# A change to a kernel

A Trainium2 kernel in Tile for eight cores. Each change is traced through the code before it is run; then its result is given, and at the end why.

## The reference

~~~python
import numpy as np
import jax
import jax.numpy as jnp
def _softmax(x, axis=-1):
    return jax.nn.softmax(x, axis=axis)
def _gelu(x):
    return jax.nn.gelu(x, approximate=True)
def _silu(x):
    return jax.nn.silu(x)
def _sigmoid(x):
    return jax.nn.sigmoid(x)
def _layernorm(x, axis=-1, eps=1e-05):
    m = jnp.mean(x, axis=axis, keepdims=True)
    v = jnp.var(x, axis=axis, keepdims=True)
    return (x - m) / jnp.sqrt(v + eps)
def _scatter_add(tgt, idx, src, axis=0):
    return tgt.at[idx].add(src)
def _segment_sum(src, seg, n):
    return jax.ops.segment_sum(src, seg, n)
kernel_name = 'mk_adaln_d1_jaxref_r8_377d10'
def setup_float32(seed: int=0):
    np.random.seed(seed)
    _w = jnp.asarray
    def _L0_attn_setup():
        import jax, jax.numpy as jnp
        import numpy as np
        B, T, C = (4, 512, 128)
        key = jax.random.key(0)
        x = jax.random.normal(key, (B, T, C), dtype=jnp.float32)
        return {'x': x}
    _L0_attn_in = _L0_attn_setup()
    def _L0_ffn_setup():
        import jax, jax.numpy as jnp
        import numpy as np
        B, SEQ, D, E, F = (4, 128, 128, 8, 512)
        CAPACITY = 2
        key = jax.random.key(0)
        ks = jax.random.split(key, 8)
        x = jax.random.normal(ks[0], (B, SEQ, D), jnp.float32)
        gate_weight = jax.random.normal(ks[1], (E, D), jnp.float32) * 0.006
        W1 = jax.random.normal(ks[2], (E, D, F), jnp.float32) * (1.0 / np.sqrt(D))
        b1 = jnp.zeros((E, F), jnp.float32)
        W2 = jax.random.normal(ks[3], (E, F, D), jnp.float32) * (1.0 / np.sqrt(F))
        b2 = jnp.zeros((E, D), jnp.float32)
        Ws1 = jax.random.normal(ks[4], (D, F), jnp.float32) * (1.0 / np.sqrt(D))
        bs1 = jnp.zeros((F,), jnp.float32)
        Ws2 = jax.random.normal(ks[5], (F, D), jnp.float32) * (1.0 / np.sqrt(F))
        bs2 = jnp.zeros((D,), jnp.float32)
        return {'x': x, 'gate_weight': gate_weight, 'W1': W1, 'b1': b1, 'W2': W2, 'b2': b2, 'Ws1': Ws1, 'bs1': bs1, 'Ws2': Ws2, 'bs2': bs2}
    _L0_ffn_in = _L0_ffn_setup()
    _L0_c = _w((lambda *s: np.random.randn(*s).astype(np.float32) * 0.05)(2, 128))
    _L0_wmod = _w((lambda *s: np.random.randn(*s).astype(np.float32) * 0.05)(128, 6 * 128) * 128 ** (-0.5))
    _d = {'L0_attn_x': _L0_attn_in['x'], 'L0_ffn_gate_weight': _L0_ffn_in['gate_weight'], 'L0_ffn_W1': _L0_ffn_in['W1'], 'L0_ffn_b1': _L0_ffn_in['b1'], 'L0_ffn_W2': _L0_ffn_in['W2'], 'L0_ffn_b2': _L0_ffn_in['b2'], 'L0_ffn_Ws1': _L0_ffn_in['Ws1'], 'L0_ffn_bs1': _L0_ffn_in['bs1'], 'L0_ffn_Ws2': _L0_ffn_in['Ws2'], 'L0_ffn_bs2': _L0_ffn_in['bs2'], 'L0_c': _L0_c, 'L0_wmod': _L0_wmod}
    _x0 = _d['L0_attn_x']
    _d['L0_attn_x'] = jax.random.normal(jax.random.fold_in(jax.random.key(0), 1), (2, 2048, 128), dtype=_x0.dtype)
    del _x0
    return _d
def reference_float32(L0_attn_x, L0_ffn_gate_weight, L0_ffn_W1, L0_ffn_b1, L0_ffn_W2, L0_ffn_b2, L0_ffn_Ws1, L0_ffn_bs1, L0_ffn_Ws2, L0_ffn_bs2, L0_c, L0_wmod):
    def _L0_attn_ref(x):
        import jax, jax.numpy as jnp
        import numpy as np
        B, T, C = (4, 512, 128)
        t = x.shape[1]
        tril = jnp.tril(jnp.ones((t, t), dtype=x.dtype))
        wei = jnp.where(tril == 0, -jnp.inf, jnp.zeros((t, t), dtype=x.dtype))
        wei = jax.nn.softmax(wei, axis=-1)
        out = jnp.einsum('ts,bsc->btc', wei, x)
        return out
    def _L0_ffn_ref(x, gate_weight, W1, b1, W2, b2, Ws1, bs1, Ws2, bs2):
        import jax, jax.numpy as jnp
        import numpy as np
        B, SEQ, D, E, F = (4, 128, 128, 8, 512)
        CAPACITY = 2
        Bb, s, Dd = x.shape
        Ee = gate_weight.shape[0]
        xf = x.reshape(-1, Dd)
        S = xf.shape[0]
        logits = xf @ gate_weight.T
        scores = jax.nn.softmax(logits, axis=-1).T
        k = S * CAPACITY
        vals, idx = jax.lax.top_k(scores.reshape(-1), k)
        eidx = idx // S
        tidx = idx % S
        gate = jnp.zeros((Ee, S), x.dtype).at[eidx, tidx].add(vals)
        h = jax.nn.gelu(jnp.einsum('sd,edf->esf', xf, W1) + b1[:, None, :], approximate=True)
        y = jnp.einsum('esf,efd->esd', h, W2) + b2[:, None, :]
        out = jnp.einsum('es,esd->sd', gate, y)
        shared = jax.nn.gelu(xf @ Ws1 + bs1, approximate=True) @ Ws2 + bs2
        out = out + shared
        return out.reshape(Bb, s, Dd)
    x = L0_attn_x
    mod = (_silu(L0_c) @ L0_wmod).reshape(L0_c.shape[0], 6, 1, -1)
    sa, ca, ga, sb, cb, gb = (mod[:, 0], mod[:, 1], mod[:, 2], mod[:, 3], mod[:, 4], mod[:, 5])
    ga = (2 * (ga >= 0) - 1) * jnp.maximum(jnp.abs(ga), 0.25)
    gb = (2 * (gb >= 0) - 1) * jnp.maximum(jnp.abs(gb), 0.25)
    h = _layernorm(x, axis=-1) * (1 + ca) + sa
    x = x + ga * _L0_attn_ref(h)
    h = _layernorm(x, axis=-1) * (1 + cb) + sb
    x = x + gb * _L0_ffn_ref(h, L0_ffn_gate_weight, L0_ffn_W1, L0_ffn_b1, L0_ffn_W2, L0_ffn_b2, L0_ffn_Ws1, L0_ffn_bs1, L0_ffn_Ws2, L0_ffn_bs2)
    return x
_drawn_inputs = setup_float32
def setup_float32(seed=0):
    import zlib
    import numpy as np
    out = dict(_drawn_inputs(seed))
    spreads = {'L0_ffn_b1': (0.0, 2.0),
     'L0_ffn_b2': (0.0, 0.8),
     'L0_ffn_bs1': (0.0, 0.515),
     'L0_ffn_bs2': (0.0, 0.34)}
    factors = {}
    for name, (base, spread) in spreads.items():
        noise = np.random.default_rng([zlib.crc32(name.encode()), seed]).standard_normal(out[name].shape)
        drawn = base * np.exp(spread * noise) if base else spread * noise
        out[name] = jnp.asarray(drawn.astype(out[name].dtype))
    for name, factor in factors.items():
        out[name] = (out[name] * factor).astype(out[name].dtype)
    return out
def setup_inputs():
    return {k: jnp.asarray(v).astype(jnp.bfloat16) for k, v in setup_float32(0).items()}
def reference(**inputs):
    out = reference_float32(**{k: v.astype(jnp.float32) for k, v in inputs.items()})
    return jax.tree.map(lambda v: v.astype(jnp.bfloat16), out)
~~~

## The kernel

This version passes the check below.

~~~python
import numpy as np
import ml_dtypes
from concourse import mybir
import concourse.bass as bass
AF = mybir.ActivationFunctionType
ALU = mybir.AluOpType
AX = mybir.AxisListType
F32 = mybir.dt.float32
BF = mybir.dt.bfloat16
I16 = mybir.dt.int16
T = 512
KTOP = 8192.0
D = 128
E = 8
ALPHA = 0.25
RG = [list(range(8))]
def input_shard_spec():
    return {
        "L0_attn_x": ("core_a", ("core_b", "hbm"), None),
        "L0_c": ("core_a", None),
    }
def _tables():
    bf = ml_dtypes.bfloat16
    p = np.arange(128)
    caus = np.zeros((8, 128, 8, 128), np.float32)
    pref = np.zeros((8, 33, 4, 128), np.float32)
    pref[:, 32] = 1.0
    for r in range(8):
        for j in range(4):
            inv = 1.0 / (512 * (r % 4) + 4 * p + j + 1.0)
            caus[r, :, j, :] = (p[:, None] <= p[None, :]) * inv[None, :]
            caus[r, :, 4 + j, :] = (p[:, None] < p[None, :]) * inv[None, :]
            for s in range(8):
                if s // 4 == r // 4 and s < r:
                    pref[r, s, j, :] = inv
    f32c = np.zeros((128, 196), np.float32)
    f32c[:, :128] = np.eye(128) - 1.0 / 128
    f32c[:, 128:160] = np.repeat(np.eye(32), 4, axis=0)
    f32c[:, 160:192] = np.repeat(np.arange(32)[:, None] > np.arange(32)[None, :], 4, axis=0)
    f32c[:, 192:196] = np.arange(128)[:, None] % 4 == np.arange(4)[None, :]
    cst = np.zeros((128, 520), np.uint16)
    cst[:, :392] = f32c.view(np.uint16)
    cst[:, 392:] = np.eye(128).astype(bf).view(np.uint16)
    return (caus.reshape(8, 128, 1024).astype(bf), pref.reshape(8, 33, 512).astype(bf), cst.view(bf))
def kernel(tc, ins, outs):
    nc = tc.nc
    ET = mybir.EngineType
    caus_np, pref_np, cst_np = _tables()
    caus_d = nc.inline_tensor(caus_np, "tab_caus")
    pref_d = nc.inline_tensor(pref_np, "tab_pref")
    cst_d = nc.inline_tensor(cst_np, "tab_cst")
    with tc.sbuf_pool(name="sb", bufs=1) as sb, tc.sbuf_pool(name="wk", bufs=4) as wk, \
            tc.psum_pool(name="psb", bufs=2) as psb, tc.psum_pool(name="psy", bufs=2) as psy, \
            tc.psum_pool(name="psa", bufs=1) as psa, tc.psum_pool(name="psm", bufs=1) as psm:
        slots = sb.tile([8, 128], BF, name="slots")
        hall = [sb.tile([128, 8, 32], F32, name=f"hall{k}") for k in range(2)]
        every = [sb.tile([128, 8, n * D], BF, name=f"every{k}") for k, n in enumerate((2, 2))]
        with tc.collective(replica_groups=RG, shared_outs=[t[:] for t in (slots, *hall, *every)], sems=6) as cc:
            with tc.manual_schedule(engines={ET.PE, ET.DVE, ET.Activation, ET.SP, ET.Pool}):
                _body(tc, cc, ins, outs, (caus_d, pref_d, cst_d), sb, wk, psb, psy, psa, psm, slots, hall, every)
class _Plan:
    LAT = {"PE": 0.2, "ACT": 0.15, "DVE": 0.13, "Pool": 0.15, "SP": 0.1}
    AHEAD = {"PE": 0.2, "ACT": 0.1, "DVE": 0.3, "Pool": 1.2, "SP": 0.0}
    def __init__(self):
        self.ops = {}
    def add(self, name, eng, dur, prio, fn, deps=(), t0=0.0, tail=0.0):
        assert name not in self.ops
        self.ops[name] = dict(eng=eng, dur=dur, prio=prio, fn=fn, deps=list(deps), t0=t0, tail=tail)
    def run(self):
        left, end, free, order = dict(self.ops), {}, {e: 0.0 for e in self.LAT}, []
        while left:
            best = None
            for eng in self.LAT:
                cand = []
                for n, o in left.items():
                    if o["eng"] == eng and all(d in end for d in o["deps"]):
                        r = o["t0"]
                        for d in o["deps"]:
                            p = self.ops[d]
                            same = p["eng"] == eng and eng in ("PE", "ACT", "Pool") and not p["tail"]
                            r = max(r, end[d] + p["tail"] + (0.0 if same else self.LAT[p["eng"]]))
                        cand.append((max(r, free[eng]), n, o))
                if not cand:
                    continue
                first = min(c[0] for c in cand)
                s, n, o = min((c for c in cand if c[0] <= first + (self.AHEAD[eng] if c[2]["prio"] < 0 else 0.0)),
                              key=lambda c: (c[2]["prio"], c[0]))
                if best is None or s < best[0]:
                    best = (s, n, o)
            s, n, o = best
            end[n] = s + o["dur"]
            free[o["eng"]] = end[n]
            order.append((s, len(order), n))
            del left[n]
        for s, _, n in sorted(order):
            self.ops[n]["fn"]()
        return order
def _after(tc, later, earlier):
    tc.add_manual_dep(later.ins, earlier.ins.name,
                      mybir.DependencyInfo(mybir.DependencyClass.Sync, mybir.DependencyReason.DATA),
                      reason="keep the DMA queues free for the exchange")
def _body(tc, cc, ins, outs, tabs, sb, wk, psb, psy, psa, psm, slots, hall, every):
    nc = tc.nc
    V, S, P, G = nc.vector, nc.scalar, nc.tensor, nc.gpsimd
    x, c, wmod = ins["L0_attn_x"], ins["L0_c"], ins["L0_wmod"]
    caus_d, pref_d, cst_d = tabs
    sem_x, sem_h0, sem_h1, *sem_o = cc.sems
    xt = sb.tile([128, 4, D], BF, name="xt")
    nc.sync.dma_start(out=xt[:], in_=x[0].rearrange("(p j) d -> p j d", j=4))
    cT = sb.tile([128, 1], BF, name="cT")
    nc.scalar.dma_start(out=cT[:], in_=c[:, :].rearrange("o d -> d o"))
    wm = sb.tile([128, 768], BF, name="wm")
    nc.sync.dma_start(out=wm[:], in_=wmod[:, :])
    b1 = sb.tile([128, 9, 512], BF, name="b1")
    b1v = lambda lo, hi: b1[:, lo:hi].rearrange("p e f -> p (e f)").bitcast(F32)
    G.memset(b1v(0, 5), 0.0)
    eps = sb.tile([128, 1], F32, name="eps")
    V.memset(eps[:], 1e-5)
    pre = sb.tile([128, 1], F32, name="pre")
    S.activation(out=pre[:], in_=eps[:], func=AF.Gelu_apprx_tanh)
    ones = sb.tile([128, 512], BF, name="ones")
    V.memset(ones[:], 1.0)
    V.memset(b1v(5, 9), 0.0)
    tiny = sb.tile([128, 1], F32, name="tiny")
    V.memset(tiny[:], 1e-30)
    mhalf = sb.tile([128, 2], F32, name="mhalf")
    V.memset(mhalf[:], -0.5)
    sg8 = sb.tile([33, 128], BF, name="sg8")
    V.memset(sg8[:], 0.0)
    gw = sb.tile([8, D], BF, name="gw")
    cst = sb.tile([128, 520], BF, name="cst")
    nc.sync.dma_start(out=cst[:], in_=cst_d[:, :])
    nc.sync.dma_start(out=gw[:], in_=ins["L0_ffn_gate_weight"][:, :])
    f32c = cst[:, 0:392].bitcast(F32)
    ident = cst[:, 392:520]
    NW = (2, 3, 4)
    w1 = [sb.tile([128, n, 512], BF, name=f"w1_{i}") for i, n in enumerate(NW)]
    w2 = [sb.tile([128, n, 4, D], BF, name=f"w2_{i}") for i, n in enumerate((1, 4, 4))]
    w1x = lambda e: w1[0][:, e] if e < 2 else (w1[1][:, e - 2] if e < 5 else w1[2][:, e - 5])
    w2x = lambda e: w2[0][:, 0] if e == 0 else w2[1 + (e - 1) // 4][:, (e - 1) % 4]
    nc.sync.dma_start(out=w1[0][:, 0, :], in_=ins["L0_ffn_Ws1"][:, :])
    nc.sync.dma_start(out=w1[0][:, 1, :], in_=ins["L0_ffn_W1"][0])
    pid = nc.sync.partition_id()
    caus = sb.tile([128, 1024], BF, name="caus")
    nc.sync.dma_start(out=caus[:], in_=caus_d[bass.ds(pid, 1), :, :].rearrange("o p f -> (o p) f"))
    pref = sb.tile([33, 512], BF, name="pref")
    nc.sync.dma_start(out=pref[:], in_=pref_d[bass.ds(pid, 1), :, :].rearrange("o p f -> (o p) f"))
    nc.sync.dma_start(out=w1[1][:], in_=ins["L0_ffn_W1"][1:4].rearrange("e d f -> d e f"))
    G.dma_start(out=b1[0:1, 0, :], in_=ins["L0_ffn_bs1"][:].unsqueeze(0))
    G.dma_start(out=b1[0:1, 1:9, :], in_=ins["L0_ffn_b1"][:, :].unsqueeze(0))
    iot = sb.tile([128, 32, 4], I16, name="iot")
    G.iota(iot[:], pattern=[[1, 32], [0, 4]], base=0, channel_multiplier=0)
    b2 = sb.tile([33, D], BF, name="b2")
    G.memset(b2[:], 0.0)
    gT = sb.tile([33, 4, 128], BF, name="gT")
    G.memset(gT[:].rearrange("p j t -> p (j t)").bitcast(F32), 0.0)
    G.memset(gT[32:33], 1.0)
    ones32 = sb.tile([128, 128], BF, name="ones32")
    V.memset(ones32[:], 1.0 / (128 * ALPHA))
    onesf = sb.tile([32, 128], F32, name="onesf")
    V.memset(onesf[:], 1.0)
    acc = psa.tile([128, 4, D], F32, name="acc")
    for _ in range(5):
        P.matmul(acc[:], ones[:, 0:128], ones[:], start=True, stop=True)
    st1 = sb.tile([128, 4, 6], F32, name="st1")
    mv1 = sb.tile([128, 4, 2], F32, name="mv1")
    rs1 = sb.tile([128, 2, 4], F32, name="rs1")
    th = sb.tile([128, 1], F32, name="th")
    hc = sb.tile([128, 1], F32, name="hc")
    sil = sb.tile([128, 1], F32, name="sil")
    parts = sb.tile([128, 3], BF, name="parts")
    S.activation(out=th[:], in_=cT[:], func=AF.Tanh, scale=0.5)
    V.bn_stats(out=st1[:, 0], in_=xt[:, 0])
    V.tensor_scalar(out=hc[:], in0=cT[:], scalar1=0.5, scalar2=None, op0=ALU.mult)
    V.scalar_tensor_tensor(out=sil[:], in0=th[:], scalar=1.0, in1=hc[:], op0=ALU.add, op1=ALU.mult)
    V.bn_stats(out=st1[:, 1], in_=xt[:, 1])
    V.tensor_copy(out=parts[:, 0:1], in_=sil[:])
    V.bn_stats(out=st1[:, 2], in_=xt[:, 2])
    V.tensor_tensor(out=parts[:, 1:2], in0=sil[:], in1=parts[:, 0:1], op=ALU.subtract)
    rem = sb.tile([128, 1], F32, name="rem")
    V.tensor_tensor(out=rem[:], in0=sil[:], in1=parts[:, 0:1], op=ALU.subtract)
    V.bn_stats(out=st1[:, 3], in_=xt[:, 3])
    V.tensor_tensor(out=parts[:, 2:3], in0=rem[:], in1=parts[:, 1:2], op=ALU.subtract)
    for j in range(4):
        V.bn_aggr(out=mv1[:, j], in_=st1[:, j])
    S.activation(out=rs1[:, 0], in_=mv1[:, :, 1], func=AF.Sqrt, bias=eps[:], scale=1.0)
    modp = psy.tile([128, 512], F32, name="modp", tag="y")
    for k in range(2):
        P.matmul(modp[:, 0:384], parts[:, k:k + 1].broadcast_to([128, 128]), wm[:, 0:384], start=k == 0, stop=False,
                 skip_group_check=True)
    P.matmul(modp[:, 256:384], parts[:, 2:3].broadcast_to([128, 128]), wm[:, 256:384], start=False, stop=True,
             skip_group_check=True)
    colp = psm.tile([128, 512], F32, name="colp", tag="m")
    for i, base in enumerate((384, 512)):
        for k in range(3):
            P.matmul(colp[:, i:i + 1], wm[:, base:base + 128], parts[:, k:k + 1], start=k == 0, stop=k == 2)
    for k in range(3):
        P.matmul(colp[:, 256:384], parts[:, k:k + 1].broadcast_to([128, 128]), wm[:, 640:768], start=k == 0, stop=k == 2)
    gtp = psy.tile([128, 8], BF, name="gtp", tag="y")
    P.transpose(gtp[:], gw[:], ident[0:8, 0:8])
    gtc = sb.tile([128, 8], F32, name="gtc")
    S.activation(out=gtc[:], in_=gtp[:], func=AF.Copy)
    P.matmul(acc[:], ident, xt[:], start=True, stop=False, skip_group_check=True)
    def busy(pool, tag, n):
        w = pool.tile([128, 512], F32, name="busy", tag=tag)
        for _ in range(n):
            P.matmul(w[:], ones[:, 0:128], ones[:], start=True, stop=True)
    def gain(bank, name, dt):
        g2 = bank[:, 256:384]
        ab = sb.tile([128, 128], F32, name=name + "a")
        S.activation(out=ab[:], in_=g2, func=AF.Abs)
        sg = sb.tile([128, 128], F32, name=name + "s")
        S.activation(out=sg[:], in_=g2, func=AF.Sign, bias=tiny[:])
        g = sb.tile([128, 128], dt, name=name)
        return g, lambda: V.scalar_tensor_tensor(out=g[:], in0=ab[:], scalar=0.25, in1=sg[:], op0=ALU.max, op1=ALU.mult)
    gab, fa = gain(modp, "ga", F32)
    cols = sb.tile([128, 2], F32, name="cols")
    V.reciprocal(out=rs1[:, 1], in_=rs1[:, 0])
    xn = sb.tile([128, 4, D], BF, name="xn")
    totp = psy.tile([128, 512], F32, name="totp", tag="y")
    for j in range(4):
        V.tensor_scalar(out=xn[:, j], in0=xt[:, j], scalar1=mv1[:, j, 0:1], scalar2=rs1[:, 1, j:j + 1],
                        op0=ALU.subtract, op1=ALU.mult)
        P.matmul(totp[0:1, 0:128], ones[:, 0:1], xn[:, j], start=j == 0, stop=j == 3)
        if j == 0:
            V.tensor_scalar(out=cols[:, 0:1], in0=colp[:, 0:1], scalar1=1.0 / (128 * ALPHA), scalar2=None, op0=ALU.mult)
            V.tensor_scalar(out=cols[:, 1:2], in0=colp[:, 1:2], scalar1=1.0, scalar2=None, op0=ALU.add)
            A16 = sb.tile([128, 128], BF, name="A16")
            A32 = sb.tile([128, 128], F32, name="A32")
            G.tensor_scalar(out=A32[:], in0=f32c[:, 0:128], scalar1=cols[:, 1:2], scalar2=cols[:, 0:1], op0=ALU.mult, op1=ALU.add)
            S.activation(out=A16[:], in_=f32c[:, 0:128], func=AF.Identity, scale=cols[:, 1:2], bias=cols[:, 0:1])
    gbb, fb = gain(colp, "gb", BF)
    fa()
    Gr = sb.tile([128, 128], BF, name="Gr")
    V.scalar_tensor_tensor(out=Gr[:], in0=modp[:, 128:256], scalar=1.0, in1=gab[:], op0=ALU.add, op1=ALU.mult)
    tot = sb.tile([1, 128], BF, name="tot")
    totc = V.tensor_copy(out=tot[:], in_=totp[0:1, 0:128])
    cc.remote_dma_broadcast_einops(slots[:], tot[:], remote_sem=sem_x, repeat="R p f -> S (R p) f")
    xg = sb.tile([128, 4, D], BF, name="xg")
    for i in (0, 2):
        V.tensor_tensor(out=xg[:, i:i + 2], in0=xn[:, i:i + 2], in1=Gr[:].unsqueeze(1).broadcast_to([128, 2, 128]), op=ALU.mult)
    V.tensor_tensor(out=sg8[32:33], in0=modp[32:33, 0:128], in1=gab[32:33], op=ALU.mult)
    S.activation(out=pre[:], in_=eps[:], func=AF.Gelu_apprx_tanh)
    late = [nc.sync.dma_start(out=w1[2][:], in_=ins["L0_ffn_W1"][4:8].rearrange("e d f -> d e f")),
            nc.sync.dma_start(out=w2[0][:, 0], in_=ins["L0_ffn_Ws2"][:, :].rearrange("(p c) d -> p c d", c=4)),
            nc.sync.dma_start(out=w2[1][:], in_=ins["L0_ffn_W2"][0:4].rearrange("e (p c) d -> p e c d", c=4)),
            nc.sync.dma_start(out=b2[0:8], in_=ins["L0_ffn_b2"][:, :]),
            nc.sync.dma_start(out=b2[32:33], in_=ins["L0_ffn_bs2"][:].unsqueeze(0)),
            nc.sync.dma_start(out=w2[2][:], in_=ins["L0_ffn_W2"][4:8].rearrange("e (p c) d -> p e c d", c=4))]
    for d in late:
        _after(tc, d, totc)
    w1t = sb.tile([128, 9, 512], BF, name="w1t")
    def transform(e0, n=1, between=lambda: None):
        wp = psb.tile([128, 2, 512], F32, name="wp", tag="big")
        for i in range(n):
            if i:
                between()
            P.matmul(wp[:, i], A16[:], w1x(e0 + i), start=True, stop=False)
            P.matmul(wp[:, i], ones32[:], b1[:, e0 + i], start=False, stop=True)
        return lambda: S.activation(out=w1t[:, e0:e0 + n], in_=wp[:, 0:n], func=AF.Copy)
    transform(0, 2)()
    for i in range(4):
        for j in range(4):
            m = j if i <= j else 4 + j
            P.matmul(acc[:, j], caus[:, m * 128:(m + 1) * 128], xg[:, i], start=False, stop=False, skip_group_check=True)
    gwh = sb.tile([128, 2, 8], BF, name="gwh")
    fb()
    cc.wait_inc(sem_x, 16, acquire=[slots[:]])
    V.tensor_tensor(out=sg8[0:8], in0=slots[:], in1=Gr[0:8], op=ALU.mult)
    for j in range(4):
        P.matmul(acc[:, j], pref[:, j * 128:(j + 1) * 128], sg8[:], start=False, stop=True, skip_group_check=True)
    transform(2, 2)()
    gwp = psm.tile([128, 8], F32, name="gwp", tag="m")
    P.matmul(gwp[:], A32[:], gtc[:], start=True, stop=True)
    transform(4, 2)()
    st2 = sb.tile([128, 4, 6], F32, name="st2")
    mv2 = sb.tile([128, 4, 2], F32, name="mv2")
    rs2 = sb.tile([128, 2, 4], F32, name="rs2")
    z = sb.tile([128, 4, D], BF, name="z")
    zT = sb.tile([128, 4, 128], BF, name="zT")
    zps = [psy.tile([128, 2, 128], BF, name="zp", tag="y") for _ in range(2)]
    for hf in (0, 2):
        for j in (hf, hf + 1):
            V.bn_stats(out=st2[:, j], in_=acc[:, j])
        for j in (hf, hf + 1):
            V.bn_aggr(out=mv2[:, j], in_=st2[:, j])
        V.tensor_scalar(out=rs2[:, 0, hf:hf + 2], in0=mv2[:, hf:hf + 2, 1], scalar1=1e-5, scalar2=None, op0=ALU.add)
        G.tensor_tensor(out=rs2[:, 1, hf:hf + 2], in0=rs2[:, 0, hf:hf + 2], in1=mhalf[:], op=ALU.pow)
    def zrow(j):
        V.tensor_scalar(out=z[:, j], in0=acc[:, j], scalar1=mv2[:, j, 0:1], scalar2=rs2[:, 1, j:j + 1],
                        op0=ALU.subtract, op1=ALU.mult)
    def turn(j):
        P.transpose(zps[j // 2][:, j % 2], z[:, j], ident)
    def lift(hf):
        V.tensor_scalar(out=zT[:, 2 * hf:2 * hf + 2], in0=zps[hf][:], scalar1=ALPHA, scalar2=None, op0=ALU.add)
    for j in range(4):
        zrow(j)
    turn(0)
    evac67 = transform(6, 2, between=lambda: [turn(j) for j in (1, 2, 3)])
    lift(0)
    V.tensor_copy(out=gwh[:, 0], in_=gwp[:])
    V.tensor_tensor(out=gwh[:, 1], in0=gwp[:], in1=gwh[:, 0], op=ALU.subtract)
    lift(1)
    evac67()
    w2g = sb.tile([128, 9, 4, D], BF, name="w2g")
    b2g = sb.tile([33, D], BF, name="b2g")
    plan = _Plan()
    add = plan.add
    zTf = zT[:].rearrange("p j t -> p (j t)")
    w1v = w1t[:].rearrange("d e (p c) -> d e c p", c=4)
    hp_, h_, yp_ = {}, {}, {}
    ys = sb.tile([128, 4, 4, D], BF, name="ys")
    accs = [sb.tile([128, D], F32, name=f"accs{j}") for j in range(4)]
    o = sb.tile([128, 4, D], BF, name="o")
    gate = sb.tile([128, 4, 8], F32, name="gate")
    gate16 = sb.tile([128, 4, 8], BF, name="gate16")
    units = [[(0, 0), (1, 0)], [(2, 0), (3, 0)]] + [[(0, e), (1, e)] for e in range(1, 9)]
    units += [[(j, e), (j, e + 1)] for j in (2, 3) for e in (1, 3, 5, 7)]
    bank = {2: 0, 3: 0, 4: 1, 5: 1, 6: 2, 7: 2, 8: 3, 9: 3, 10: 4, 11: 4, 12: 5, 13: 5, 14: 6, 15: 6, 16: 7, 17: 8}
    members = {b: [u for u in bank if bank[u] == b] for b in range(9)}
    KEPT = (0, 1, 2, 3)
    BY_POOL = ()
    def up(u, part):
        if part == 0:
            hp_[u] = psb.tile([128, 2, 4, 128], F32, name="hp2", tag="big")
        (j0, e0), (j1, e1) = units[u]
        if e0 == e1:
            for ch in (2 * part, 2 * part + 1):
                P.matmul(hp_[u][:].rearrange("p a c t -> p (a c t)")[:, ch * 256:ch * 256 + 256], w1v[:, e0, ch],
                         zTf[:, j0 * 128:j0 * 128 + 256], start=True, stop=True)
        else:
            for ch in range(4):
                P.matmul(hp_[u][:, part, ch], w1v[:, (e0, e1)[part], ch], zT[:, j0], start=True, stop=True)
    def act(u):
        h_[u] = wk.tile([128, 2, 4, 128], BF, name="h", tag="h")
        S.activation(out=h_[u][:], in_=hp_[u][:], func=AF.Gelu_apprx_tanh)
    def hidden(u, i, ch):
        if units[u][0][1] == units[u][1][1]:
            return h_[u][:].rearrange("p a c t -> p (a c t)")[:, ch * 256 + i * 128:ch * 256 + i * 128 + 128]
        return h_[u][:, i, ch]
    def down(u, i):
        j, e = units[u][i]
        if e == 0:
            for ch in range(4):
                P.matmul(acc[:, j], hidden(u, i, ch), w2g[:, 0, ch], start=False, stop=True, skip_group_check=True)
            return
        b = bank[u]
        if b not in yp_:
            yp_[b] = (psm if b == 6 else psy).tile([128, 4, 128], F32, name="yp", tag="m" if b == 6 else "y")
        n = members[b].index(u) * 2 + i
        for ch in range(4):
            P.matmul(yp_[b][:, n], hidden(u, i, ch), w2g[:, e, ch], start=ch == 0, stop=ch == 3)
    def gated(j, e, src, first, last):
        if first:
            V.tensor_scalar(out=accs[j][:], in0=src, scalar1=gate[:, j, e - 1:e], scalar2=None, op0=ALU.mult)
        else:
            V.scalar_tensor_tensor(out=o[:, j] if last else accs[j][:], in0=src, scalar=gate[:, j, e - 1:e],
                                   in1=accs[j][:], op0=ALU.mult, op1=ALU.add)
    def residual(j):
        V.tensor_tensor(out=accs[j][:], in0=accs[j][:], in1=acc[:, j], op=ALU.add)
    def pool_gate(b):
        g = gate[:, 0:2, 2 * b:2 * b + 2].rearrange("p j e -> p e j").unsqueeze(3).broadcast_to([128, 2, 2, 128])
        v = ys[:, b].rearrange("p (e j) d -> p e j d", e=2)
        G.tensor_tensor(out=v, in0=v, in1=g, op=ALU.mult)
    def pool_add(b):
        for i in range(2):
            P.matmul(acc[:, 0:2], ident, ys[:, b, 2 * i:2 * i + 2], start=False, stop=True, skip_group_check=True)
    def keep(b, i):
        V.tensor_copy(out=ys[:, b, 2 * i:2 * i + 2], in_=yp_[b][:, 2 * i:2 * i + 2])
    def fold(e, eng):
        eng.tensor_tensor(out=w2g[:, e], in0=w2x(e), in1=gbb[:].unsqueeze(1).broadcast_to([128, 4, 128]), op=ALU.mult)
    def foldb():
        G.tensor_tensor(out=b2g[:], in0=b2[:], in1=gbb[0:33], op=ALU.mult)
    def share(k):
        j0, n = ((0, 2), (2, 1), (3, 1))[k]
        e = (every[0][:], every[1][:, :, 0:128], every[1][:, :, 128:256])[k]
        cc.remote_dma_broadcast_einops(e, o[:, j0:j0 + n].rearrange("p j d -> p (j d)"), remote_sem=sem_o[k],
                                       repeat="R p f -> S p R f")
    def store(k):
        for i in ((0,), (1, 2))[k]:
            cc.wait_inc(sem_o[i], 16, acquire=[every[k][:]])
        dst = outs[0][:, :, :].flatten_outer_dims().rearrange("(r p j) d -> p r (j d)", r=8, j=4)
        nc.sync.dma_start(out=dst[:, :, k * 256:k * 256 + 256], in_=every[k][:])
    lgp = psm.tile([128, 4, 8], F32, name="lgp", tag="m")
    for j in range(4):
        P.matmul(lgp[:, j], zT[:, j], gwh[:, 0], start=True, stop=False)
        P.matmul(lgp[:, j], zT[:, j], gwh[:, 1], start=False, stop=True)
    mx = sb.tile([128, 4], F32, name="mx")
    sh = sb.tile([128, 4, 8], F32, name="sh")
    tnh = sb.tile([128, 4, 8], F32, name="tnh")
    den = sb.tile([128, 4, 8], F32, name="den")
    ex = sb.tile([128, 4, 8], F32, name="ex")
    sm = sb.tile([128, 2, 4], F32, name="sm")
    sc = sb.tile([128, 4, 8], F32, name="sc")
    bc = lambda ap: ap.unsqueeze(2).broadcast_to([128, 4, 8])
    spread = lambda a: a[:].rearrange("p (g c) -> p g c", c=4).unsqueeze(2).broadcast_to([128, 8, 32, 4])
    iota4 = iot[:].unsqueeze(1).broadcast_to([128, 8, 32, 4])
    last = [None]
    def chain(name, eng, dur, fn, tail=0.0):
        add(name, eng, dur, -1, fn, [last[0]] if last[0] else [], tail=tail, t0=0.1)
        last[0] = name
    chain("mx", "DVE", 0.1, lambda: V.tensor_reduce(out=mx[:], in_=lgp[:], axis=AX.X, op=ALU.max))
    chain("sh", "DVE", 0.1, lambda: V.tensor_tensor(out=sh[:], in0=lgp[:], in1=bc(mx[:]), op=ALU.subtract))
    chain("tnh", "ACT", 0.12, lambda: S.activation(out=tnh[:], in_=sh[:], func=AF.Tanh, scale=0.5))
    chain("den", "DVE", 0.09, lambda: V.tensor_scalar(out=den[:], in0=tnh[:], scalar1=-1.0, scalar2=1.0, op0=ALU.mult,
                                                      op1=ALU.add))
    chain("rden", "DVE", 0.27, lambda: V.reciprocal(out=den[:], in_=den[:]))
    chain("ex", "DVE", 0.1, lambda: V.scalar_tensor_tensor(out=ex[:], in0=tnh[:], scalar=1.0, in1=den[:], op0=ALU.add,
                                                           op1=ALU.mult))
    chain("sum", "DVE", 0.1, lambda: V.reduce_sum(out=sm[:, 0], in_=ex[:], axis=AX.X))
    chain("rsum", "DVE", 0.1, lambda: V.reciprocal(out=sm[:, 1], in_=sm[:, 0]))
    u64 = sb.tile([128, 4, 8], F32, name="u64")
    uf = u64[:].rearrange("p j e -> p (j e)")
    chain("u64", "DVE", 0.1, lambda: V.scalar_tensor_tensor(out=u64[:], in0=ex[:], scalar=64.0, in1=bc(sm[:, 1]), op0=ALU.mult,
                                                            op1=ALU.mult))
    small = lambda n, dt: sb.tile([128, 32], dt, name=n)
    a0, b0, a1, b1d, a1s = (small(n, I16) for n in ("a0", "b0", "a1", "b1d", "a1s"))
    f0, f1, f2, hi, w_ = (small(n, F32) for n in ("f0", "f1", "f2", "hi", "w_"))
    hot = [sb.tile([128, 8, 32, 4], BF, name=f"hot{k}") for k in range(4)]
    c32 = sb.tile([128, 1], F32, name="c32")
    c1 = sb.tile([128, 1], F32, name="c1")
    thr = sb.tile([128, 1], F32, name="thr")
    off = lambda name, dur, fn, dep: add(name, "DVE", dur, 0.5, fn, dep)
    sts = V.scalar_tensor_tensor
    chain("a0", "DVE", 0.09, lambda: V.tensor_scalar(out=a0[:], in0=uf, scalar1=-0.5, scalar2=31.0, op0=ALU.add, op1=ALU.min))
    chain("f0", "DVE", 0.1, lambda: V.tensor_tensor(out=f0[:], in0=uf, in1=a0[:], op=ALU.subtract))
    chain("hot0", "DVE", 0.6, lambda: V.tensor_tensor(out=hot[0][:], in0=spread(a0), in1=iota4, op=ALU.is_equal))
    chain("b0", "DVE", 0.09, lambda: V.tensor_scalar(out=b0[:], in0=f0[:], scalar1=32.0, scalar2=-0.5, op0=ALU.mult, op1=ALU.add))
    chain("hot1", "DVE", 0.6, lambda: V.tensor_tensor(out=hot[1][:], in0=spread(b0), in1=iota4, op=ALU.is_ge))
    off("f1", 0.1, lambda: sts(out=f1[:], in0=f0[:], scalar=32.0, in1=b0[:], op0=ALU.mult, op1=ALU.subtract), ["hot1"])
    off("hi", 0.1, lambda: sts(out=hi[:], in0=a0[:], scalar=32.0, in1=b0[:], op0=ALU.mult, op1=ALU.add), ["hot1"])
    off("a1", 0.09, lambda: V.tensor_scalar(out=a1[:], in0=f1[:], scalar1=31.0, scalar2=-0.5, op0=ALU.mult, op1=ALU.add), ["f1"])
    off("f2", 0.1, lambda: sts(out=f2[:], in0=f1[:], scalar=31.0, in1=a1[:], op0=ALU.mult, op1=ALU.subtract), ["a1"])
    off("w_", 0.1, lambda: sts(out=w_[:], in0=hi[:], scalar=32.0, in1=a1[:], op0=ALU.mult, op1=ALU.add), ["a1", "hi"])
    off("b1d", 0.09, lambda: V.tensor_scalar(out=b1d[:], in0=f2[:], scalar1=32.0, scalar2=-0.5, op0=ALU.mult, op1=ALU.add),
        ["f2"])
    off("hot3", 0.6, lambda: V.tensor_tensor(out=hot[3][:], in0=spread(b1d), in1=iota4, op=ALU.is_ge), ["b1d"])
    off("sc", 0.09, lambda: V.tensor_scalar(out=sc[:], in0=u64[:], scalar1=1.0 / 64, scalar2=None, op0=ALU.mult), ["hot1"])
    def rank(k, more=()):
        diag = sb.tile([128, 32, 4], F32, name=f"diag{k}")
        hist = sb.tile([128, 32], F32, name=f"hist{k}")
        hs = sb.tile([128, 32], F32, name=f"hs{k}")
        ge = sb.tile([32, 32], F32, name=f"ge{k}")
        na = sb.tile([32, 1], F32, name=f"na{k}")
        ps = {}
        sem = (sem_h0, sem_h1)[k]
        def count():
            ps["h"] = psm.tile([128, 32, 4], F32, name="hp", tag="m")
            for i in range(8):
                P.matmul(ps["h"][:], hot[2 * k][:, i], hot[2 * k + 1][:, i], start=i == 0, stop=i == 7)
        def cumul():
            ps["c"] = psm.tile([32, 32], F32, name="cp", tag="m")
            P.matmul(ps["c"][:], f32c[:, 128:160], hs[:], start=True, stop=False)
            P.matmul(ps["c"][:], f32c[:, 160:192], hs[:, 0:1].broadcast_to([128, 32]), start=False, stop=True)
        def cell():
            ps["n"] = psm.tile([128, 1], F32, name="np_", tag="m")
            P.matmul(ps["n"][:], onesf[:], na[:], start=True, stop=True)
        def send():
            cc.remote_dma_broadcast_einops(hall[k][:], hist[:], remote_sem=sem, repeat="R p f -> S p R f")
            cc.wait_inc(sem, 16, acquire=[hall[k][:]])
        chain(f"count{k}", "PE", 0.53, count)
        plan.ops[f"count{k}"]["deps"] += list(more)
        chain(f"diag{k}", "DVE", 0.2, lambda: V.tensor_tensor(
            out=diag[:], in0=ps["h"][:], in1=f32c[:, 192:196].unsqueeze(1).broadcast_to([128, 32, 4]), op=ALU.mult))
        chain(f"hist{k}", "DVE", 0.2, lambda: V.reduce_sum(out=hist[:], in_=diag[:], axis=AX.X))
        chain(f"send{k}", "Pool", 0.1, send, tail=0.8)
        chain(f"hs{k}", "DVE", 0.34, lambda: V.reduce_sum(out=hs[:], in_=hall[k][:].rearrange("a s b -> a b s"), axis=AX.X))
        chain(f"cumul{k}", "PE", 0.24, cumul)
        chain(f"ge{k}", "DVE", 0.1, lambda: V.tensor_scalar(out=ge[:], in0=ps["c"][:], scalar1=KTOP, scalar2=None,
                                                            op0=ALU.is_ge, op1=ALU.add, accum_out=na[:]))
        chain(f"cell{k}", "PE", 0.24, cell)
        return ps
    ps0 = rank(0)
    chain("c32", "DVE", 0.07, lambda: V.tensor_scalar(out=c32[:], in0=ps0["n"][:], scalar1=-1.0, scalar2=32.0, op0=ALU.add,
                                                      op1=ALU.mult))
    chain("a1s", "DVE", 0.15, lambda: V.tensor_scalar(out=a1s[:], in0=w_[:], scalar1=c32[:], scalar2=31.0, op0=ALU.subtract,
                                                      op1=ALU.min))
    chain("hot2", "DVE", 0.6, lambda: V.tensor_tensor(out=hot[2][:], in0=spread(a1s), in1=iota4, op=ALU.is_equal))
    plan.ops["a1s"]["deps"].append("w_")
    ps1 = rank(1, ["hot3"])
    off("c1", 0.07, lambda: V.tensor_scalar(out=c1[:], in0=c32[:], scalar1=1.0 / 1024, scalar2=-1.0 / (32 * 992), op0=ALU.mult,
                                            op1=ALU.add), ["c32"])
    chain("thr", "DVE", 0.07, lambda: V.tensor_scalar(out=thr[:], in0=ps1["n"][:], scalar1=1.0 / (32 * 992), scalar2=c1[:],
                                                      op0=ALU.mult, op1=ALU.add))
    plan.ops["thr"]["deps"] += ["c1", "sc"]
    chain("gate", "DVE", 0.16, lambda: sts(out=gate[:], in0=u64[:], scalar=thr[:], in1=sc[:], op0=ALU.is_ge, op1=ALU.mult))
    chain("gate16", "DVE", 0.09, lambda: V.tensor_copy(out=gate16[:], in_=gate[:]))
    gTp_ = {}
    def gturn():
        gTp_[0] = psm.tile([8, 4, 128], BF, name="gTp", tag="m")
        for j in range(4):
            P.transpose(gTp_[0][:, j], gate16[:, j], ident)
    def bias_e():
        for j in range(4):
            P.matmul(acc[:, j], gT[:, j], b2g[:], start=False, stop=True, skip_group_check=True)
    chain("gturn", "PE", 0.3, gturn)
    chain("gTc", "DVE", 0.33, lambda: V.tensor_copy(out=gT[0:8], in_=gTp_[0][:]))
    chain("bias_e", "PE", 0.3, bias_e)
    arrive = lambda e: 0.0
    for e in range(9):
        by_v = e in (2, 4)
        add(f"fold{e}", "DVE" if by_v else "Pool", 0.335 if by_v else 1.107, e, lambda e=e, n=V if by_v else G: fold(e, n),
            t0=arrive(e))
        if e == 4:
            add("foldb", "Pool", 0.38, 4.5, foldb)
    big = []
    for u in range(18):
        if u == 6:
            ev = {}
            add("tr8", "PE", 0.53, u - 0.5, lambda ev=ev: ev.update(f=transform(8)), big[-2:-1])
            add("ev8", "ACT", 0.48, u - 0.5, lambda ev=ev: ev["f"](), ["tr8"])
            big.append("ev8")
        for part in range(2):
            add(f"up{u}{part}", "PE", 0.262, u, lambda u=u, part=part: up(u, part),
                [f"up{u}0"] if part else big[-2:-1] + (["ev8"] if max(e for _, e in units[u]) == 8 else []))
        add(f"act{u}", "ACT", 0.904, u, lambda u=u: act(u), [f"up{u}1"])
        big.append(f"act{u}")
        for i in range(2):
            j, e = units[u][i]
            dep = [f"act{u}", f"fold{e}"] + ([f"down{u}0"] if i else [])
            b = bank.get(u)
            if b is not None and b >= 2:
                dep += ["gTc"] if b == 6 else [f"free{b - (2 if b < 6 else 3)}"]
            add(f"down{u}{i}", "PE", 0.265, u + 2.5, lambda u=u, i=i: down(u, i), dep)
    left = {j: [] for j in range(4)}
    pooled = []
    for b in range(9):
        us = members[b]
        done = [f"down{u}1" for u in us]
        if b in KEPT:
            for i in range(2):
                add(f"keep{b}{i}", "DVE", 0.33, 1, lambda b=b, i=i: keep(b, i), done)
            add(f"free{b}", "DVE", 0.0, 1, lambda: None, [f"keep{b}0", f"keep{b}1"])
            if b in BY_POOL:
                add(f"pg{b}", "Pool", 1.0, 20 + b, lambda b=b: pool_gate(b), [f"free{b}", "gate"])
                add(f"pa{b}", "PE", 0.27, 7, lambda b=b: pool_add(b), [f"pg{b}"])
                pooled.append(f"pa{b}")
                continue
        for m, u in enumerate(us):
            for i in range(2):
                j, e = units[u][i]
                left[j].append((e, b, 2 * m + i, [f"free{b}"] if b in KEPT else done))
        if b not in KEPT:
            add(f"free{b}", "DVE", 0.0, 2 + b, lambda: None, [f"g{j}_{e}" for u in us for j, e in units[u]])
    prev = {}
    for j, row in left.items():
        for n, (e, b, pos, dep) in enumerate(row):
            src = ys[:, b, pos] if b in KEPT else None
            if n == len(row) - 3:
                add(f"res{j}", "DVE", 0.23, 2.5 + b, lambda j=j: residual(j),
                    [prev[j], "bias_e", "down01" if j < 2 else "down11"] + (pooled if j < 2 else []))
                prev[j] = f"res{j}"
            add(f"g{j}_{e}", "DVE", 0.263, 2 + b, lambda j=j, e=e, b=b, pos=pos, n=n, k=len(row): gated(
                j, e, ys[:, b, pos] if b in KEPT else yp_[b][:, pos], n == 0, n == k - 1),
                dep + (["gate"] if n == 0 else [prev[j]]))
            prev[j] = f"g{j}_{e}"
    for k, js in enumerate(((0, 1), (2,), (3,))):
        add(f"share{k}", "Pool", 0.1, -1, lambda k=k: share(k), [prev[j] for j in js])
    add("store0", "SP", 0.1, 0, lambda: store(0), ["share0"])
    add("store1", "SP", 0.1, 0, lambda: store(1), ["share1", "share2"])
    plan.run()
~~~

## The check

Each version is built for the chip and then run in the instruction-level simulator with its race detector on. The run must end, and the outputs must be finite and agree with the reference within bounds. A version can fail by a data race, a semaphore race, a deadlock, NaN or inf, wrong values, a read of memory that it has not written, or a refusal by the build. The simulator fills memory that was never written with NaN and refuses most reads of bytes that still belong to an earlier tile. Tile gives a tile its slot at its first write; tiles of one tag take their slots in the order in which the code first writes them, while other ready work may be reordered; a deadlock over slots is found when the kernel is built. The race detector takes semaphore waits and drains, with what follows from them, as order. Queue order serves between TensorE's matmuls and transposes, except in the row-tile case below; on another engine it does not order a compute instruction's write after an earlier compute instruction's read, whatever the distance. It also counts as data races, when nothing orders them, two engines on one PSUM bank and 32-partition quadrant, reads included; two matmuls from different row tiles of one tiling mode into one bank and quadrant; and two Pool instructions in which different Q7 cores both read or both write the same 16 partitions, the cores being counted from each operand's start partition. A wait on an engine's compute instruction covers its earlier compute instructions. Most reads of SBUF or PSUM bytes last written under another tensor's name are refused, padding included.

## Change 1, to the kernel above

~~~diff
--- before.py
+++ after.py
@@ -250,14 +250,17 @@
     for d in late:
         _after(tc, d, totc)
     w1t = sb.tile([128, 9, 512], BF, name="w1t")
-    def transform(e0, n=1, between=lambda: None):
+    def transform(e0, n=1, between=lambda: None, apart=False):
         wp = psb.tile([128, 2, 512], F32, name="wp", tag="big")
         for i in range(n):
             if i:
+                if apart:
+                    S.activation(out=w1t[:, e0], in_=wp[:, 0], func=AF.Copy)
                 between()
             P.matmul(wp[:, i], A16[:], w1x(e0 + i), start=True, stop=False)
             P.matmul(wp[:, i], ones32[:], b1[:, e0 + i], start=False, stop=True)
-        return lambda: S.activation(out=w1t[:, e0:e0 + n], in_=wp[:, 0:n], func=AF.Copy)
+        lo = n - 1 if apart else 0
+        return lambda: S.activation(out=w1t[:, e0 + lo:e0 + n], in_=wp[:, lo:n], func=AF.Copy)
     transform(0, 2)()
     for i in range(4):
         for j in range(4):
@@ -311,6 +314,7 @@
     hp_, h_, yp_ = {}, {}, {}
     ys = sb.tile([128, 4, 4, D], BF, name="ys")
     accs = [sb.tile([128, D], F32, name=f"accs{j}") for j in range(4)]
+    accb = {j: sb.tile([128, D], F32, name=f"accb{j}") for j in (2, 3)}
     o = sb.tile([128, 4, D], BF, name="o")
     gate = sb.tile([128, 4, 8], F32, name="gate")
     gate16 = sb.tile([128, 4, 8], BF, name="gate16")
@@ -319,7 +323,7 @@
     bank = {2: 0, 3: 0, 4: 1, 5: 1, 6: 2, 7: 2, 8: 3, 9: 3, 10: 4, 11: 4, 12: 5, 13: 5, 14: 6, 15: 6, 16: 7, 17: 8}
     members = {b: [u for u in bank if bank[u] == b] for b in range(9)}
     KEPT = (0, 1, 2, 3)
-    BY_POOL = ()
+    BY_POOL = (0, 1)
     def up(u, part):
         if part == 0:
             hp_[u] = psb.tile([128, 2, 4, 128], F32, name="hp2", tag="big")
@@ -350,12 +354,14 @@
         n = members[b].index(u) * 2 + i
         for ch in range(4):
             P.matmul(yp_[b][:, n], hidden(u, i, ch), w2g[:, e, ch], start=ch == 0, stop=ch == 3)
-    def gated(j, e, src, first, last):
+    def gated(dst, j, e, src, first, last):
         if first:
-            V.tensor_scalar(out=accs[j][:], in0=src, scalar1=gate[:, j, e - 1:e], scalar2=None, op0=ALU.mult)
+            V.tensor_scalar(out=dst, in0=src, scalar1=gate[:, j, e - 1:e], scalar2=None, op0=ALU.mult)
         else:
-            V.scalar_tensor_tensor(out=o[:, j] if last else accs[j][:], in0=src, scalar=gate[:, j, e - 1:e],
-                                   in1=accs[j][:], op0=ALU.mult, op1=ALU.add)
+            V.scalar_tensor_tensor(out=o[:, j] if last else dst, in0=src, scalar=gate[:, j, e - 1:e],
+                                   in1=dst, op0=ALU.mult, op1=ALU.add)
+    def merge(j):
+        V.tensor_tensor(out=accs[j][:], in0=accs[j][:], in1=accb[j][:], op=ALU.add)
     def residual(j):
         V.tensor_tensor(out=accs[j][:], in0=accs[j][:], in1=acc[:, j], op=ALU.add)
     def pool_gate(b):
@@ -544,16 +550,24 @@
             add(f"free{b}", "DVE", 0.0, 2 + b, lambda: None, [f"g{j}_{e}" for u in us for j, e in units[u]])
     prev = {}
     for j, row in left.items():
+        pb = None
         for n, (e, b, pos, dep) in enumerate(row):
-            src = ys[:, b, pos] if b in KEPT else None
-            if n == len(row) - 3:
+            if n == (2 if j < 2 else 4):
                 add(f"res{j}", "DVE", 0.23, 2.5 + b, lambda j=j: residual(j),
                     [prev[j], "bias_e", "down01" if j < 2 else "down11"] + (pooled if j < 2 else []))
                 prev[j] = f"res{j}"
-            add(f"g{j}_{e}", "DVE", 0.263, 2 + b, lambda j=j, e=e, b=b, pos=pos, n=n, k=len(row): gated(
-                j, e, ys[:, b, pos] if b in KEPT else yp_[b][:, pos], n == 0, n == k - 1),
-                dep + (["gate"] if n == 0 else [prev[j]]))
-            prev[j] = f"g{j}_{e}"
+            if j >= 2 and n == 6:
+                add(f"mrg{j}", "DVE", 0.2, 1.9 + b, lambda j=j: merge(j), [prev[j], pb])
+                prev[j] = f"mrg{j}"
+            side = j >= 2 and n in (1, 3, 5)
+            before = pb if side else prev.get(j)
+            add(f"g{j}_{e}", "DVE", 0.263, 2 + b, lambda j=j, e=e, b=b, pos=pos, n=n, k=len(row), side=side: gated(
+                (accb if side else accs)[j][:], j, e, ys[:, b, pos] if b in KEPT else yp_[b][:, pos], n == 0 or side and n == 1,
+                n == k - 1), dep + ([before] if before else ["gate"]))
+            if side:
+                pb = f"g{j}_{e}"
+            else:
+                prev[j] = f"g{j}_{e}"
     for k, js in enumerate(((0, 1), (2,), (3,))):
         add(f"share{k}", "Pool", 0.1, -1, lambda k=k: share(k), [prev[j] for j in js])
     add("store0", "SP", 0.1, 0, lambda: store(0), ["share0"])
~~~

### Trace

1. The diff, hunk by hunk.
- `transform` gains `apart=False`, which can split the PSUM evacuation (tag "big", `w1t`).
- `accb` adds two fp32 [128,128] SBUF tiles for j = 2, 3.
- `BY_POOL = (0, 1)` turns on `pool_gate`/`pool_add` for banks 0 and 1 (`ys`, `gate`, `acc`).
- `gated` takes its destination, and `merge` is new.
- The row loop moves `res`, adds a side chain for j ≥ 2, and adds `mrg2`/`mrg3`.
- No semaphore, pool or tile tag changes.

2. Does `apart` change any instruction? The calls are `transform(0, 2)`, `(2, 2)`, `(4, 2)`, `transform(6, 2, between=...)` and `transform(8)`, and none passes `apart`. Hence `lo = 0` and the return is the old `w1t[:, e0:e0 + n]` from `wp[:, 0:n]`. The hunk is inert.

3. Space: `accb` is 2 × 512 B per partition. The large tiles (`b1`, `w1`, `w2`, `w1t`, `w2g` at 9216 each, `every` 8192, `hot` 8192, `h` 8192, `ys` 4096) come to roughly 75 KiB, far below the usable amount of about 208 KiB. PSUM gains no tile.

4. Are banks 0 and 1 indexed correctly by `pool_gate`? `units[2..5]` are the pairs (0,e),(1,e) for e = 1..4. `members[0] = [2, 3]` holds e = 1, 2, and `members[1] = [4, 5]` holds e = 3, 4. `down` writes position `index*2 + i`, so the positions are (e1,j0),(e1,j1),(e2,j0),(e2,j1), e outer and j inner. `ys[:, b].rearrange("p (e j) d -> p e j d", e=2)` matches. The gate slice `2 * b:2 * b + 2` with column e−1 gives columns 0,1 for b = 0 and 2,3 for b = 1, transposed to "p e j". The values land on the right expert and token block.

5. Operands of that Pool op: `ys` is SBUF bf16, `gate` SBUF fp32, both starting at partition 0, with three free dimensions (e step 1, j step 8, d step 0 for the gate). GpSimd touches no PSUM here. Each Q7 core reads and rewrites its own 16 partitions, so core ownership never crosses. The output exactly overlays the first input, element for element. No integer dtype or narrow PSUM write arises.

6. Are the bytes there first? `pg{b}` depends on `free{b}` (keeps 0 and 1 of that bank, covering positions 0..3) and on `gate`. `plan.run` emits by start time, and a dependent starts no earlier than its dependency's end, so program order has `keep`, `gate`, then `pool_gate`, then `pool_add`. Tile sees DVE write, Pool read/write and PE read under the one name `ys` and places the waits.

7. `pool_add`: for i = 0, 1 it multiplies `ident` into `acc[:, 0:2]`, 256 fp32 columns inside the one bank of `acc`, moving shape [128,2,128]. i = 0 adds e1 for j0,j1 and i = 1 adds e2. The bits were set by the opening `P.matmul(acc[:], ident, xt[:], start=True...)` over the full bank, and no later `first_mm` hits `acc`, so by the Trainium skill's PSUM page these accumulate. That is intended, since `residual` later adds `acc[:, j]` into `accs`.

8. Could `residual(0)` read `acc` before the Pool terms arrive? Its deps include `pooled`, filled with `pa0`, `pa1` by the bank loop, which finishes before the row loop. `res2`/`res3` read other columns of the bank while `pa` may be near; the engine pair on one bank is serialised by Tile's same-bank tracking. `bias_e` and `down01`/`down11` also remain deps.

9. Rows for j = 0: after the `continue`, the entries are e5,e6 (bank 2) and e7,e8 (bank 3), length 4.
- n = 0: `prev.get` is None, so the dep is "gate"; `first` writes `accs[0]`.
- n = 1: chained; `side` is False, so `first` is False.
- n = 2: `res0`, then g0_7.
- n = 3: `n == k - 1`, output to `o[:, 0]`.

Experts 1..4 come through `acc`. Every term counts once.

10. Rows for j = 2: e1..e4 from bank 4, e5..e8 from bank 5.
- n = 0 starts `accs`.
- n = 1 has `pb` None, depends on "gate", and `side and n == 1` makes it a `tensor_scalar` write of `accb`.
- n = 2 goes to `accs`, n = 3 to `accb`, `res2` precedes n = 4, and n = 5 goes to `accb`.
- At n = 6 `mrg2` depends on g2_5 and g2_6 and sums both.
- n = 6 goes to `accs`, n = 7 reads `accs` and writes `o[:, 2]`.

j = 3 is the same over banks 6, 7, 8. `accb` is never read before g_2 writes it, and never written after the merge. The lambda binds `side`, `b`, `pos`, `n` as defaults.

11. Dangling names: does anything still depend on g0_1..g1_4? `free0..3` depend on keeps, and `free4..8` name only g2/g3 entries, all still created. `share` uses `prev[j]`, which ends at g{j}_8. No lookup misses.

12. Deadlock over slots is the serious question, since the plan reorders. Tag "y": bank 7 waits `free4` = g2_1..g2_4, bank 8 waits `free5`; those reads therefore precede the new first write in code. Bank 6 follows `gTc` on tag "m". Tag "big" still follows the act two places back.

13. Tag "h" (four slots) has no plan edge: act u reuses the slot last read by down{u−4}1. By the model's durations, gate arrives near 14.1, `gturn` near 14.5, act17 starts near 16.6 and needs `down13`, which needs only `free3` (keeps) and folds. Pool's `pg` has priority 20+b and needs gate, so it follows the sends and folds and ends near 16.2; `pa` then takes PE near 16.4, after down13. The folds that feed the downs are not delayed. DVE loses eight gating ops and gains two merges, so `free4` comes no later in substance. The slot order stays safe on this hand estimate.

14. Pool order near the end: `share0` depends on g0_8, which lies behind `res0` and `pa1`, hence behind `pg1`. No Pool instruction ahead of `pg` waits for something behind it.

15. Accuracy: eight (j, e) products are rounded once more to bf16 after gating, then summed in fp32. The outputs are bf16, so the extra error is of that order.

16. Forecast: no fault found. The riskiest new access is `residual` reading `acc[:, 0:2]` against `pool_add`, closed by `(pooled if j < 2 else [])`. The remaining doubt is the hand-estimated schedule for the "h" slots and the mixed-dtype Pool multiply.

Verdict before the run: it passes the check (chance of passing: 88 in 100).

### Result

The version passed the check.

## Why change 1 passed

A near version gave wrong values:

~~~text
AssertionError: relative error 7.076708e-01 > 2e-2
assert 0.7076708287815406 < 0.02
~~~

From that version to this one (the hunks that bear on the fault; 3 others are left out):

~~~diff
--- before.py
+++ after.py
@@ -320,5 +324,5 @@
     members = {b: [u for u in bank if bank[u] == b] for b in range(9)}
     KEPT = (0, 1, 2, 3)
-    BY_POOL = (0, 1, 2)
+    BY_POOL = (0, 1)
     def up(u, part):
         if part == 0:
@@ -545,14 +551,22 @@
     prev = {}
     for j, row in left.items():
+        pb = None
         for n, (e, b, pos, dep) in enumerate(row):
-            src = ys[:, b, pos] if b in KEPT else None
-            if n == len(row) - 3:
+            if n == (2 if j < 2 else 4):
                 add(f"res{j}", "DVE", 0.23, 2.5 + b, lambda j=j: residual(j),
                     [prev[j], "bias_e", "down01" if j < 2 else "down11"] + (pooled if j < 2 else []))
                 prev[j] = f"res{j}"
-            add(f"g{j}_{e}", "DVE", 0.263, 2 + b, lambda j=j, e=e, b=b, pos=pos, n=n, k=len(row): gated(
-                j, e, ys[:, b, pos] if b in KEPT else yp_[b][:, pos], n == 0, n == k - 1),
-                dep + (["gate"] if n == 0 else [prev[j]]))
-            prev[j] = f"g{j}_{e}"
+            if j >= 2 and n == 6:
+                add(f"mrg{j}", "DVE", 0.2, 1.9 + b, lambda j=j: merge(j), [prev[j], pb])
+                prev[j] = f"mrg{j}"
+            side = j >= 2 and n in (1, 3, 5)
+            before = pb if side else prev.get(j)
+            add(f"g{j}_{e}", "DVE", 0.263, 2 + b, lambda j=j, e=e, b=b, pos=pos, n=n, k=len(row), side=side: gated(
+                (accb if side else accs)[j][:], j, e, ys[:, b, pos] if b in KEPT else yp_[b][:, pos], n == 0 or side and n == 1,
+                n == k - 1), dep + ([before] if before else ["gate"]))
+            if side:
+                pb = f"g{j}_{e}"
+            else:
+                prev[j] = f"g{j}_{e}"
     for k, js in enumerate(((0, 1), (2,), (3,))):
         add(f"share{k}", "Pool", 0.1, -1, lambda k=k: share(k), [prev[j] for j in js])
~~~

The place most likely to break is the two-token-block tail for j = 0, 1, where `residual(j)` is emitted only if the row loop reaches a particular n. Bank 2 and bank 3 stay on the vector path, so each of those rows has four entries (e5 to e8). `if n == (2 if j < 2 else 4):` fires at n = 2, and `res0`/`res1` add `acc`, which holds x, attention, the shared expert, bias and the pooled experts 1 to 4.

The near version had `BY_POOL = (0, 1, 2)`, leaving only e7 and e8: row length 2. Its test `if n == len(row) - 3:` compared n with −1, so neither residual was ever added to the plan. `o[:, 0:2]` then held only the two gated terms, finite but without the rest. The message names no line, but the code fixes the cause. Half the tokens losing nearly everything gives about √0.5 = 0.707, likely the reported 0.7077.

The deciding rule comes from the code: the row length must reach the index at which `res` is added. `BY_POOL = (0, 1)` supplies this. The new condition alone would not, since a row of two never reaches n = 2 (not run).

For j = 2, 3, eight entries reach n = 4 and the merge at n = 6.

On a chip. No chip run of this version is shown, and a pass in the simulator leaves that open.

The trace in hindsight. The forecast was right. Step 9 decided it: it ran the four-entry row and found `res0` at n = 2. Step 16 put the risk at `(pooled if j < 2 else [])`; that dependency orders the read, but only once `res` exists.

One step is false. Step 13 says down13 "needs only `free3` (keeps) and folds"; the code also gives it `act13`, and its second half `down130`. Its times carry no printed derivation: the router chain alone gives about 14.1, two `pg` after it 16.2, and the activations alone 16.6. It left out the load on PE. The ups and downs of units 0 to 13, `tr8` and the two rank rounds sum to about 17.3 there, so, taken in priority order, `down13` would end after 16.4; "after down13" for `pa` and 16.6 for act17 are therefore not borne out. The pass settles its doubt about "h" slots and step 16's doubt about the mixed-dtype Pool multiply, for the build and simulator only.

To carry over. When a change moves entries out of a list, recount the list for every group and check that each index-triggered step, here `res` in the row loop, is still reached; a step that is never created and that no other step names in its deps raises no error in the plan.
